# Reordering of the attention prologue, the last attention tile, and the soft-MoE tail across PE, ACT, DVE and Pool

A Trainium2 kernel in raw Bass, reviewed for correctness before it was run.

## The reference

~~~python
import numpy as np
import jax
import jax.numpy as jnp
def _softmax(x, axis=-1):
    return jax.nn.softmax(x, axis=axis)
def _gelu(x):
    return jax.nn.gelu(x, approximate=True)
def _silu(x):
    return jax.nn.silu(x)
def _sigmoid(x):
    return jax.nn.sigmoid(x)
def _layernorm(x, axis=-1, eps=1e-05):
    m = jnp.mean(x, axis=axis, keepdims=True)
    v = jnp.var(x, axis=axis, keepdims=True)
    return (x - m) / jnp.sqrt(v + eps)
def _scatter_add(tgt, idx, src, axis=0):
    return tgt.at[idx].add(src)
def _segment_sum(src, seg, n):
    return jax.ops.segment_sum(src, seg, n)
kernel_name = 'mk_xattn_ffn_d1_seqx_r8_d5d75f'
def setup_inputs(seed: int=0):
    np.random.seed(seed)
    _w = jnp.asarray
    def _rec_inputs():
        import jax
        import jax.numpy as jnp
        _rk = jax.random.key(seed)
        x = -0.0002928 + 1 * jax.random.normal(jax.random.fold_in(_rk, 1), (8, 56, 128), jnp.float32)
        _lenS = 56 - jax.random.randint(jax.random.fold_in(_rk, 7), (8,), 0, max(1, 56 // 4) + 1, jnp.int32)
        _lenS2 = 1500 - jax.random.randint(jax.random.fold_in(_rk, 8), (8,), 0, max(1, 1500 // 4) + 1, jnp.int32)
        _ctx_1024P = jax.random.normal(jax.random.fold_in(_rk, 11), (8, 16, 128), jnp.float32)
        _ctx_1024c = jax.random.dirichlet(jax.random.fold_in(_rk, 511), 0.3 * jnp.ones((16,), jnp.float32), (8, 1500))
        _ctx_1024t = jnp.einsum('bsk,bkd->bsd', _ctx_1024c, _ctx_1024P)
        _ctx_1024t = _ctx_1024t * jax.lax.rsqrt(jnp.mean(jnp.square(_ctx_1024t)) + 1e-12) * 0.953939
        ctx_1024 = -1.39393e-06 + 0.999914 * (_ctx_1024t + 0.3 * jax.random.normal(jax.random.fold_in(_rk, 611), (8, 1500, 128), jnp.float32))
        return (x, ctx_1024)
    x, ctx_1024 = _rec_inputs()
    def _L0_xattn_setup():
        import jax, jax.numpy as jnp
        import numpy as np
        HEADS = 16
        DIM_HEAD = 64
        QUERY_DIM = 128
        INNER = HEADS * DIM_HEAD
        SCALE = DIM_HEAD ** (-0.5)
        key = jax.random.key(seed)
        ks = jax.random.split(key, 6)
        B, N, M = (2, 256, 256)
        x = jax.random.normal(ks[0], (B, N, QUERY_DIM), dtype=jnp.float32)
        context = jax.random.normal(ks[1], (B, M, QUERY_DIM), dtype=jnp.float32)
        s = QUERY_DIM ** (-0.5)
        Wq = jax.random.normal(ks[2], (QUERY_DIM, INNER), dtype=jnp.float32) * s
        Wk = jax.random.normal(ks[3], (QUERY_DIM, INNER), dtype=jnp.float32) * s
        Wv = jax.random.normal(ks[4], (QUERY_DIM, INNER), dtype=jnp.float32) * s
        Wo = jax.random.normal(ks[5], (INNER, QUERY_DIM), dtype=jnp.float32) * INNER ** (-0.5)
        return {'x': x, 'context': context, 'Wq': Wq, 'Wk': Wk, 'Wv': Wv, 'Wo': Wo}
    _L0_xattn_all = _L0_xattn_setup()
    _L0_xattn_in = {k: v for k, v in _L0_xattn_all.items() if k in ('Wq', 'Wk', 'Wv', 'Wo')}
    del _L0_xattn_all
    def _L0_ffn_setup():
        import jax, jax.numpy as jnp
        import numpy as np
        T, Z, D_DIM = (8, 256, 128)
        N_EXP, P_SLOT, H = (64, 32, 128)
        LN_EPS = 1e-05
        key = jax.random.key(seed)
        k = jax.random.split(key, 5)
        s = 0.02
        return {'x': jax.random.normal(k[0], (T, Z, D_DIM), dtype=jnp.float32), 'phi_w': jax.random.normal(k[1], (N_EXP * P_SLOT, D_DIM), dtype=jnp.float32) * s, 'phi_b': jax.random.normal(k[2], (N_EXP * P_SLOT,), dtype=jnp.float32) * s, 'expert_w': jax.random.normal(k[3], (N_EXP, D_DIM, H), dtype=jnp.float32) * s, 'expert_b': jax.random.normal(k[4], (N_EXP, H), dtype=jnp.float32) * s}
    _L0_ffn_all = _L0_ffn_setup()
    _L0_ffn_in = {k: v for k, v in _L0_ffn_all.items() if k in ('phi_w', 'phi_b', 'expert_w', 'expert_b')}
    del _L0_ffn_all
    return {'x': x, 'ctx_1024': ctx_1024, 'L0_xattn_Wq': _L0_xattn_in['Wq'], 'L0_xattn_Wk': _L0_xattn_in['Wk'], 'L0_xattn_Wv': _L0_xattn_in['Wv'], 'L0_xattn_Wo': _L0_xattn_in['Wo'], 'L0_ffn_phi_w': _L0_ffn_in['phi_w'], 'L0_ffn_phi_b': _L0_ffn_in['phi_b'], 'L0_ffn_expert_w': _L0_ffn_in['expert_w'], 'L0_ffn_expert_b': _L0_ffn_in['expert_b']}
def reference(x, ctx_1024, L0_xattn_Wq, L0_xattn_Wk, L0_xattn_Wv, L0_xattn_Wo, L0_ffn_phi_w, L0_ffn_phi_b, L0_ffn_expert_w, L0_ffn_expert_b):
    import jax
    import jax.numpy as jnp
    def _L0_xattn_ref(x, context, Wq, Wk, Wv, Wo):
        import jax, jax.numpy as jnp
        import numpy as np
        HEADS = 16
        DIM_HEAD = 64
        QUERY_DIM = 128
        INNER = HEADS * DIM_HEAD
        SCALE = DIM_HEAD ** (-0.5)
        B, N, _ = x.shape
        M = context.shape[1]
        q = (x @ Wq).reshape(B, N, HEADS, DIM_HEAD)
        k = (context @ Wk).reshape(B, M, HEADS, DIM_HEAD)
        v = (context @ Wv).reshape(B, M, HEADS, DIM_HEAD)
        sim = jnp.einsum('bihd,bjhd->bhij', q, k) * SCALE
        attn = jax.nn.softmax(sim, axis=-1)
        out = jnp.einsum('bhij,bjhd->bihd', attn, v)
        out = out.reshape(B, N, INNER)
        return out @ Wo
    def _L0_ffn_ref(x, phi_w, phi_b, expert_w, expert_b):
        import jax, jax.numpy as jnp
        import numpy as np
        T, Z, D_DIM = (8, 256, 128)
        N_EXP, P_SLOT, H = (64, 32, 128)
        LN_EPS = 1e-05
        t, z, d = x.shape
        n = expert_w.shape[0]
        p = phi_w.shape[0] // n
        logits = (jnp.einsum('tzd,ed->tze', x, phi_w) + phi_b).reshape(t, z, n, p)
        D = jax.nn.softmax(logits, axis=3)
        C = jax.nn.softmax(logits, axis=2)
        X_tilde = jnp.einsum('tznp,tzd->npd', D, x)
        X_tilde = jnp.clip(X_tilde, -33000.0, 65000.0)
        mu = jnp.mean(X_tilde, axis=-1, keepdims=True)
        var = jnp.mean(jnp.square(X_tilde - mu), axis=-1, keepdims=True)
        X_tilde = (X_tilde - mu) * jax.lax.rsqrt(var + LN_EPS)
        X_tilde = jnp.tanh(X_tilde)
        Y_tilde = jnp.einsum('npd,ndH->npH', X_tilde, expert_w) + expert_b[:, None, :]
        Y = jnp.einsum('tznp,npH->tzH', C, Y_tilde)
        return Y
    x = x + _L0_xattn_ref(_layernorm(x, axis=-1), ctx_1024, L0_xattn_Wq, L0_xattn_Wk, L0_xattn_Wv, L0_xattn_Wo)
    x = x + _L0_ffn_ref(_layernorm(x, axis=-1), L0_ffn_phi_w, L0_ffn_phi_b, L0_ffn_expert_w, L0_ffn_expert_b)
    return x
_drawn_inputs = setup_inputs
def setup_inputs(seed=0):
    import zlib
    import numpy as np
    out = dict(_drawn_inputs(seed))
    spreads = {}
    factors = {'L0_ffn_phi_w': 2.776, 'L0_ffn_phi_b': 29.937}
    for name, (base, spread) in spreads.items():
        noise = np.random.default_rng([zlib.crc32(name.encode()), seed]).standard_normal(out[name].shape)
        drawn = base * np.exp(spread * noise) if base else spread * noise
        out[name] = jnp.asarray(drawn.astype(out[name].dtype))
    for name, factor in factors.items():
        out[name] = (out[name] * factor).astype(out[name].dtype)
    return out
~~~

## The kernel before

This version passed the check below.

Parts that the change does not touch are left out, as marked.

~~~python
from contextlib import ExitStack
import concourse.bass as bass
from concourse import mybir
F32 = mybir.dt.float32
F32R = mybir.dt.float32r
ALU = mybir.AluOpType
ACT = mybir.ActivationFunctionType
AX = mybir.AxisListType
def xattn_softmoe_kernel(
    nc: bass.Bass,
    x: bass.AP,
    ctx_1024: bass.AP,
    Wq: bass.AP,
    Wk: bass.AP,
    Wv: bass.AP,
    Wo: bass.AP,
    phi_w: bass.AP,
    phi_b: bass.AP,
    expert_w: bass.AP,
    expert_b: bass.AP,
    out: bass.AP,
):
    B, T, D = x.shape
    M = ctx_1024.shape[1]
    INNER = Wq.shape[1]
    DH = 64
    HEADS = INNER // DH
    ROWS = HEADS * T
    NT = ROWS // 128
    NC = 12
    CK = M // NC
    KB = 3
    KW = M // KB
    CPB = NC // KB
    PAIRS = B // 2
    PT = 2 * T
    TOK = B * T
    EPS = 1e-5
    SCALE = DH ** -0.5
    N_EXP, _, H = expert_w.shape
    SLOTS = phi_w.shape[0]
    P_SLOT = SLOTS // N_EXP
    NS = SLOTS // 128
    EPT = 128 // P_SLOT
    NQ = TOK // PT
    LC = SLOTS // 512
    BW = 256
    BR = SLOTS // BW
    assert ROWS == NT * 128 and NT == 7 and M == NC * CK and KW <= 512 and D == 128
    GROUPS = ((0, 3), (3, 7))
# ... lines 51 to 54 left out
    with ExitStack() as ctx:
        def sem(name):
            return ctx.enter_context(nc.semaphore(name))
        def sb(name, shape, dt=F32):
            return ctx.enter_context(nc.sbuf_tensor(name, shape, dt))
        scores = ctx.enter_context(nc.psum_tensor("scores", [128, KB, 512], F32))
        turned = ctx.enter_context(nc.psum_tensor("turned", [128, 2, 512], F32))
        acc = ctx.enter_context(nc.psum_tensor("acc", [128, 512], F32))
        misc = ctx.enter_context(nc.psum_tensor("misc", [128, 2, 512], F32))
# ... lines 64 to 91 left out
        TILE = nbytes([1, NC, 128])
# ... lines 93 to 260 left out
        RING = (T0, T1, S1, S2)
        LOGIT_BANKS = ((M0, M1, M0, M1), (M1, M0, M1, M0), (M0, M1, M1, S1), RING)
        SLOT_BANKS = (S0, ACC, M1, M0)
# ... lines 264 to 267 left out
        LAST = PAIRS - 1
        HALF = SLOTS // 2
        OUT_BANKS = (M0, S0, ACC)
        PARTS = ((0, LAST - 1), (LAST - 1, LAST), (LAST, NQ))
        block = ctx.enter_context(nc.Block())
        @block.sync
        def _(sp):
            sp.dma_start(x_sb[:, :, :], x_v).then_inc(x_in, 16)
            for k in range(KB):
                chunks = slice(CPB * k, CPB * k + CPB)
                sp.dma_start(ctx_raw[:, chunks, :], ctx_v[0][:, chunks, :]).then_inc(ctx0_in[k], 16)
            def load_ctx(b):
                sp.wait_ge(ctxT_pe, KB * b)
# ... lines 281 to 302 left out
        def _(pool):
# ... lines 304 to 312 left out
            gp.tensor_tensor(pick[:, :], ident[:, 0:BR], ident[:, 32:32 + BR], ALU.add).then_inc(pick_ready, 1)
            def split_ctx(b, a, first=False):
                if first:
                    for k in range(KB):
# ... lines 317 to 320 left out
                gp.tensor_tensor(ctx_nh[a][:, :, :].rearrange("p j d -> p (j d)"),
                                 ctx_raw[:, :, :].rearrange("p j d -> p (j d)"),
                                 zero[0:CK, :].broadcast_to([CK, NC * D]), ALU.add).then_inc(nat_hi, 1)
                pool.wait_ge(nat_hi, b + 1)
                gp.tensor_tensor(ctx_nl[a][:, :, :], ctx_raw[:, :, :],
# ... lines 326 to 349 left out
            def dispatch_shift(q):
                pool.wait_ge(dmax_dve, q + 1)
                gp.tensor_tensor(by_expert(disp[q]), by_expert(logit[q]),
                                 dmax[q][:, :].unsqueeze(2).broadcast_to([PT, N_EXP, P_SLOT]),
                                 ALU.subtract).then_inc(dsub_pool, 1)
            def dispatch_scale(q):
                pool.wait_ge(drec_dve, q + 1)
                gp.tensor_tensor(by_expert(disp[q]), by_expert(disp[q]),
                                 dsum[q][:, :].unsqueeze(2).broadcast_to([PT, N_EXP, P_SLOT]),
                                 ALU.mult).then_inc(disp_pool, 1)
            def combine_scale(q, end=SLOTS):
                pool.wait_ge(crec_dve, q + 1)
                part = comb[q][:, 0:end].rearrange("p (n s) -> p n s", s=P_SLOT)
# ... lines 363 to 383 left out
            def slot_root(r):
                pool.wait_ge(var_dve, r + 1)
                gp.tensor_tensor(xt_rs[:, 4 * r:4 * r + 4], xt_var[:, 4 * r:4 * r + 4], neghalf[:, 0:4],
                                 ALU.pow).then_inc(rs_pool, 1)
            dispatch_shift(0)
            root(2, 2, LAST)
            dispatch_scale(0)
            combine_scale(0)
            dispatch_shift(1)
            dispatch_scale(1)
            dispatch_shift(2)
            root(3, LAST, NQ)
            combine_shift(2)
            dispatch_scale(2)
            combine_scale(1)
            slot_root(0)
            combine_shift(LAST)
            slot_root(1)
            slot_root(2)
            slot_root(3)
            combine_scale(2, HALF)
            combine_scale(LAST, HALF)
        @block.tensor
        def _(pe):
            mm = nc.tensor.matmul
            tr = nc.tensor.transpose
            def turn_ctx(b, k, m, first=False):
                if first:
                    pe.wait_ge(ctx0_in[k], 16)
                else:
                    pe.wait_ge(ctx_in, 16 * b)
                for c in range(CPB):
                    last = tr(misc[:, m, CK * c:CK * c + CK], ctx_raw[:, CPB * k + c, :], ident[0:CK, 0:CK])
                last.then_inc(ctxT_pe, 1)
            def make_qk(i, r, m):
                for c in range(4):
                    last = mm(misc[:, m, PT * c:PT * c + PT], wqk[:, 4 * r + c, :],
                              xnT[:, bass.ds(i * PT, PT)], start=True, stop=True)
                last.then_inc(qk_pe, 1)
            def turn_weight(w, half, k):
# ... lines 424 to 426 left out
                last.then_inc(setup_pe, 1)
            def head_products(wT, right, r, k):
                p = DH * (r % 2)
                for c in range(4):
# ... lines 431 to 439 left out
            pe.wait_ge(xn_ready, 1)
            for q in range(NQ):
                last = tr(bank(ACC)[:, PT * q:PT * q + PT], xn[:, q, :], ident[0:PT, 0:PT])
            last.then_inc(setup_pe, 1)
            turn_ctx(0, 1, 0, first=True)
            pe.wait_ge(wk_in, 16)
            turn_weight(wk_sb, 0, S2)
            turn_weight(wk_sb, 1, T0)
            pe.wait_ge(ctxT_lo, 1)
            turn_ctx(0, 2, 1, first=True)
            pe.wait_ge(setup_dve, 3)
            head_products(wqT, wkT, 0, T1)
            head_products(wqT, wkT, 1, ACC)
            pe.wait_ge(setup_act, 3)
            pe.wait_ge(setup_dve, 4)
            pe.wait_ge(ctxT_lo, 2)
            make_qk(0, 0, 0)
            def make_scores(g, a, t):
                wait(pe, exp_act, g)
                rows = slice(128 * t, 128 * t + 128)
                hi = qk_h[a][:, :, :].rearrange("p h t -> p (h t)")[:, rows]
                lo = qk_l[a][:, :, :].rearrange("p h t -> p (h t)")[:, rows]
                for k in range(KB):
                    o = scores[:, k, 0:KW]
                    keys = slice(KW * k, KW * k + KW)
                    mm(o, hi, ctx_th[a][:, keys], start=True, stop=False)
                    mm(o, hi, ctx_tl[a][:, keys], start=False, stop=False)
                    mm(o, lo, ctx_th[a][:, keys], start=False, stop=True).then_inc(scores_pe, 1)
            def turn_probs(g, u, k):
                m = (KB * u + k) % 2
                wait(pe, pT_lo, KB * g + k - 1)
                if k == 0:
                    pe.wait_ge(exp_act, g + 1)
                for c in range(CPB):
                    j = CPB * k + c
                    last = tr(turned[0:CK, m, 128 * c:128 * c + 128], prob[u][:, CK * j:CK * j + CK],
                              ident[:, :])
                last.then_inc(turned_pe, 1)
            def context_product(b, a, grp, chunks):
                t0, t1 = GROUPS[grp]
                o = acc[:, 0:128 * (t1 - t0)].rearrange("p (t r) -> p t r", r=128)
                if chunks[0] == 0:
                    pe.wait_ge(pT_lo, KB * (b * NT + t1))
                    pe.wait_ge(ctx_nat, b + 1)
                    wait(pe, oT_dve, b * 2 + grp)
                for j in chunks:
                    hi, lo = pT_h[0:CK, t0:t1, j, :], pT_l[0:CK, t0:t1, j, :]
                    mm(o, ctx_nh[a][:, j, :], hi, start=(j == 0), stop=False)
                    mm(o, ctx_nh[a][:, j, :], lo, start=False, stop=False)
                    last = mm(o, ctx_nl[a][:, j, :], hi, start=False, stop=(j == NC - 1))
                if chunks[-1] == NC - 1:
                    last.then_inc(pv_pe, 1)
            def spread_rden(a, grp, m):
                t0, t1 = GROUPS[grp]
                for t in range(t0, t1):
                    last = tr(misc[:, m, 128 * (t - t0):128 * (t - t0) + 128],
                              rden[:, a * NT + t:a * NT + t + 1].broadcast_to([128, 128]), ident[:, :])
                last.then_inc(rbc_pe, 1)
            def project(r):
# ... lines 499 to 515 left out
            def logits(q, c):
                o = bank(LOGIT_BANKS[q][c])[0:PT, :]
                mm(o, x2nT[:, PT * q:PT * q + PT], phiT[:, 512 * c:512 * c + 512], start=True, stop=False)
                for e in range(512 // BW):
                    row = 512 // BW * c + e
                    last = mm(o[:, BW * e:BW * e + BW], pick[:, row:row + 1].broadcast_to([128, PT]),
                              b_hl[:, :], start=False, stop=(e == 512 // BW - 1))
                last.then_inc(logit_pe, 1)
            def early(a, t, mid):
# ... lines 525 to 543 left out
                if at_ == (0, 4, True):
                    pe.wait_ge(ctxT_lo, KB * (b + 1) + 1)
                    turn_x2n(1, 0, 2, M1)
                if at_ == (0, 5, True):
                    pe.wait_ge(ctxT_lo, KB * (b + 1) + 2)
                    pe.wait_ge(phi_cp, 4)
                    pe.wait_ge(x2nT_act, 1)
# ... lines 551 to 553 left out
                if at_ == (0, 6, True):
                    pe.wait_ge(ctxT_lo, KB * (b + 1) + 3)
                    logits(0, 1)
                if at_ == (1, 0, True):
# ... lines 558 to 571 left out
                if at_ == (1, 3, True):
                    pe.wait_ge(logit_act, LC + 1)
                    logits(1, 2)
                if at_ == (1, 3, False):
                    pe.wait_ge(logit_act, LC + 2)
                    logits(1, 3)
# ... lines 578 to 580 left out
                if at_ == (1, 5, True):
                    pe.wait_ge(logit_act, 2 * LC)
                    pe.wait_ge(x2nT_act, 2)
                    logits(2, 0)
                if at_ == (1, 5, False):
                    logits(2, 1)
                if at_ == (1, 6, True):
                    pe.wait_ge(logit_act, 2 * LC + 2)
                    logits(2, 2)
            def half(i, a, first=False, last=False):
                b = i * 2 + a
                ending = isinstance(i, int) and i == LAST
                for t in range(NT):
                    g = b * NT + t
                    before = not (first and t == 0)
                    u = (a + t + 1) % 2
                    if t == 0:
                        pe.wait_ge(ctxT_lo, KB * (b + 1))
                        if a == 1:
                            pe.wait_ge(qkb_lo, i + 1)
                    if a == 0:
                        pe.wait_ge(qk_lo, i * 4 + rounds_of_qk(t))
                    make_scores(g, a, t)
                    if before:
                        turn_probs(g - 1, u, 0)
                        turn_probs(g - 1, u, 1)
                    if ending:
                        early(a, t, True)
                    if first:
                        if t == 0:
                            make_qk(0, 1, 1)
                            pe.wait_ge(setup_act, 3)
                            head_products(wqT, wkT, 2, T0)
                            head_products(wqT, wkT, 3, T1)
                            pe.wait_ge(wvo_in, 32)
                            turn_weight(wv_sb, 0, ACC)
                            pe.wait_ge(setup_act, 4)
                            pe.wait_ge(setup_dve, 5)
                            pe.wait_ge(qk_lo, 1)
                            make_qk(0, 2, 0)
                        if t == 1:
                            pe.wait_ge(setup_act, 5)
                            turn_weight(wv_sb, 1, ACC)
                            pe.wait_ge(qk_lo, 2)
                            make_qk(0, 3, 1)
                        if t == 2:
                            pe.wait_ge(setup_dve, 6)
                            head_products(wvT, wo_sb, 0, ACC)
                            pe.wait_ge(qk_lo, 3)
                            head_products(wvT, wo_sb, 2, M0)
                            pe.wait_ge(qk_lo, 4)
                            turn_ctx(1, 0, 1)
                        if t == 3:
                            pe.wait_ge(setup_act, 6)
                            head_products(wvT, wo_sb, 1, ACC)
                            pe.wait_ge(setup_dve, 7)
                            turn_ctx(1, 1, 0)
                            pe.wait_ge(ctxT_lo, KB + 1)
                            head_products(wvT, wo_sb, 3, M1)
                        if t == 4:
                            pe.wait_ge(setup_dve, 8)
                            turn_ctx(1, 2, 1)
                    if 1 <= t <= 3 and not first:
                        share = (b - 1, 1 - a, 1, range(4 * t - 4, 4 * t))
                    elif t >= 4 and last:
                        share = (b, a, 0, range(4 * t - 16, 4 * t - 12))
                    elif t >= 4:
                        share = (b, a, 0, range(3 * t - 12, 3 * t - 9))
                    elif t == 0 and not first:
                        share = (b - 1, 1 - a, 0, range(9, NC))
                    else:
                        share = None
                    if first and t == 4:
                        pe.wait_ge(setup_act, 7)
                    if share:
                        context_product(*share[0:3], share[3][0:-1])
# ... lines 657 to 660 left out
                    if a == 1 and t == 0 and not last:
                        wait(pe, y_act, i)
                        pe.wait_ge(ctxT_lo, KB * b + 2)
                        make_qk(i + 1, 0, 0)
                    if t == 1 and not first:
# ... lines 666 to 670 left out
                    if 2 <= t <= 4 and not last and not first:
                        k = t - 2
                        if k == 2:
                            pe.wait_ge(ctxT_lo, KB * (b + 1) + 1)
                        elif k == 1:
                            wait(pe, rbc_act, b * 2)
# ... lines 677 to 683 left out
                    if a == 1 and 4 <= t <= 6 and not last:
                        if t < 6:
                            pe.wait_ge(ctxT_lo, KB * (b + 1) + (t - 2))
                        else:
                            pe.wait_ge(qk_lo, (i + 1) * 4 + 2)
                        make_qk(i + 1, t - 3, (t - 3) % 2)
                    if a == 0 and t == 5 and not first:
                        pe.wait_ge(oT_dve, b * 2)
                        pe.wait_ge(ctxT_lo, KB * (b + 1) + 2)
                        if ending:
                            pe.wait_ge(logit_act, 1)
                        project(0)
                    if t == 6:
# ... lines 697 to 699 left out
                        if a == 0:
                            pe.wait_ge(ctxT_lo, KB * (b + 1) + 3)
                            if ending:
                                pe.wait_ge(logit_act, 2)
# ... lines 704 to 736 left out
                    for c in range(4):
                        k = 4 * r + c
                        last = tr(bank(RING[r])[:, PT * c:PT * c + PT], comb[q][:, 128 * k:128 * k + 128],
                                  ident[0:PT, 0:PT])
                    last.then_inc(combT_pe, 1)
            G = B * NT
            turn_probs(G - 1, 1, 0)
            turn_probs(G - 1, 1, 1)
            pe.wait_ge(logit_act, 2 * LC + 3)
            pe.wait_ge(rden_dve, 2 * B)
            spread_rden(1, 1, 1)
            turn_probs(G - 1, 1, 2)
            logits(2, 3)
            context_product(B - 1, 1, 1, range(NC))
            pe.wait_ge(oT_dve, 2 * B)
            project(0)
            project(1).then_inc(y_pe, 1)
            pe.wait_ge(disp_pool, 1)
            slots_in(0, 0)
            pe.wait_ge(y_act, PAIRS)
            turn_y(LAST, NQ, M0)
            slots_in(0, 1)
            pe.wait_ge(rbc_act, 2 * B)
            slots_in(0, 2)
            turn_x2n(3, LAST, NQ, M0)
            pe.wait_ge(x2nT_act, 3)
            pe.wait_ge(logit_act, 3 * LC)
# ... lines 764 to 837 left out
        def _(act):
# ... lines 839 to 843 left out
            nc.scalar.activation(lnvar[:, :], lnvar[:, :], ACT.Sqrt).then_inc(ln_std, 1)
            def copy_out(n, dst, k, scale=None):
                act.wait_ge(setup_pe, n)
                if scale:
                    return nc.scalar.mul(dst, blocks4(bank(k)), scale).then_inc(setup_act, 1)
                return nc.scalar.copy(dst, blocks4(bank(k))).then_inc(setup_act, 1)
            def hi_ctx(b, a, k, m):
                act.wait_ge(ctxT_pe, KB * b + (k + 1))
                nc.scalar.copy(ctx_th[a][:, KW * k:KW * k + KW], misc[:, m, 0:KW]).then_inc(ctxT_hi, 1)
            def hi_qk(i, r, m):
                act.wait_ge(qk_pe, i * 4 + (r + 1))
                if r == 0:
# ... lines 856 to 858 left out
                nc.scalar.copy(qk_h[0][:, 4 * r:4 * r + 4, :], both[:, 0]).then_inc(qk_hi, 1)
            def hi_probs(g, u, t, k):
                act.wait_ge(turned_pe, KB * g + (k + 1))
                nc.scalar.copy(pT_h[0:CK, t, CPB * k:CPB * k + CPB, :],
                               turned[0:CK, (KB * u + k) % 2, :].rearrange("p (c r) -> p c r", c=CPB)
                               ).then_inc(pT_hi, 1)
            def exp_tile(g, u, a, t):
                act.wait_ge(negmax_dve, g + 1)
                nc.scalar.activation(prob[u][:, :].rearrange("p (k w) -> p k w", k=KB), scores[:, :, 0:KW],
                                     ACT.Exp, bias=negmax[:, u:u + 1],
                                     accum_out=den[:, a * NT + t:a * NT + t + 1]).then_inc(exp_act, 1)
            def copy_rbc(n, grp, m):
                act.wait_ge(rbc_pe, n)
                wait(act, oT_dve, n - 1)
# ... lines 873 to 877 left out
            def copy_phi(n, k):
                act.wait_ge(phi_pe, n + 1)
                nc.scalar.copy(phiT[:, 512 * n:512 * n + 512], bank(k)).then_inc(phi_cp, 1)
            def copy_x2nT(n, q0, q1, k):
                act.wait_ge(x2nT_pe, n)
                nc.scalar.copy(x2nT[:, PT * q0:PT * q1], bank(k)[:, 0:PT * (q1 - q0)]).then_inc(x2nT_act, 1)
# ... lines 884 to 895 left out
            def last_dispatch_exp(c):
                cols = slice(512 * c, 512 * c + 512)
                act.wait_ge(last_dsub, c + 1)
                nc.scalar.activation(disp[LAST][:, cols], disp[LAST][:, cols], ACT.Exp).then_inc(last_dexp, 1)
            def combine_exp(q):
                if q >= 2:
                    act.wait_ge(csub_pool, q - 1)
# ... lines 903 to 905 left out
            def early(a, t, mid):
# ... lines 907 to 925 left out
                if at_ == (1, 2, True):
                    copy_logits(1, 0)
                if at_ == (1, 2, False):
                    copy_logits(1, 1)
                    dispatch_exp(0)
                if at_ == (1, 3, True):
                    copy_logits(1, 2)
                if at_ == (1, 3, False):
                    copy_logits(1, 3)
                if at_ == (1, 4, False):
                    combine_exp(0)
                if at_ == (1, 4, True):
                    copy_x2nT(2, 2, LAST, M1)
                if at_ == (1, 5, True):
                    copy_logits(2, 0)
                if at_ == (1, 5, False):
                    copy_logits(2, 1)
                if at_ == (1, 6, True):
                    copy_logits(2, 2)
            def half(i, a, first=False, last=False):
                b = i * 2 + a
                ending = isinstance(i, int) and i == LAST
                for t in range(NT):
                    g = b * NT + t
                    u = (a + t) % 2
                    before = not (first and t == 0)
                    if before:
                        hi_probs(g - 1, 1 - u, (t - 1) % NT, 0)
                    exp_tile(g, u, a, t)
                    if ending:
                        early(a, t, True)
                    if before:
                        hi_probs(g - 1, 1 - u, (t - 1) % NT, 1)
                        hi_probs(g - 1, 1 - u, (t - 1) % NT, 2)
                    if first:
                        if t == 0:
                            hi_qk(0, 1, 1)
                            copy_out(8, wqk[:, 8:16:2, :], T0, SCALE)
                            copy_out(10, wvT[:, 0:4, :], ACC)
                            hi_qk(0, 2, 0)
                        if t == 1:
                            hi_qk(0, 3, 1)
                        if t == 2:
                            copy_out(12, wvo[:, 0:8:2, :], ACC)
                            hi_ctx(1, 1, 0, 1)
                        if t == 3:
                            copy_out(14, wvo[:, 1:8:2, :], ACC)
                            hi_ctx(1, 1, 1, 0)
                        if t == 4:
                            hi_ctx(1, 1, 2, 1)
                    if a == 1 and t == 0 and not last:
                        hi_qk(i + 1, 0, 0)
                    if t == 1 and not first:
                        copy_rbc(b * 2, 1, a)
                    if 2 <= t <= 4 and not last and not first:
                        hi_ctx(b + 1, 1 - a, t - 2, (t - 1 + a) % 2)
                    if a == 1 and 4 <= t <= 6 and not last:
                        hi_qk(i + 1, t - 3, (t - 3) % 2)
                    if t == 6:
                        if a == 0 and not first:
                            copy_y(i - 1)
                        copy_rbc(b * 2 + 1, 0, 1 - a)
                    if ending:
                        early(a, t, False)
            copy_out(2, wqT[:, 4:8, :], S1)
            hi_ctx(0, 0, 0, 1)
            hi_ctx(0, 0, 1, 0)
            copy_out(5, wkT[:, 4:8, :], T0)
            hi_ctx(0, 0, 2, 1)
            copy_out(6, wqk[:, 0:8:2, :], T1, SCALE)
            hi_qk(0, 0, 0)
            half(0, 0, first=True)
            half(0, 1)
            with act.Fori(1, LAST) as i:
                half(i, 0)
                half(i, 1)
            half(LAST, 0)
            half(LAST, 1, last=True)
            G = B * NT
            hi_probs(G - 1, 1, NT - 1, 0)
            hi_probs(G - 1, 1, NT - 1, 1)
            copy_rbc(2 * B, 1, 1)
            hi_probs(G - 1, 1, NT - 1, 2)
            copy_logits(2, 3)
            dispatch_exp(1)
            combine_exp(1)
            copy_y(LAST)
            dispatch_exp(2)
            copy_x2nT(3, LAST, NQ, M0)
            copy_logits(3, 0)
            copy_logits(3, 1)
            copy_logits(3, 2)
            last_dispatch_exp(0)
            copy_logits(3, 3)
            last_dispatch_exp(1)
            combine_exp(2)
            last_dispatch_exp(2)
            last_dispatch_exp(3)
            copy_combT(0)
            copy_combT(1)
            def tanh_slots(r):
                act.wait_ge(nb_dve, r + 1)
                for k in range(4 * r, 4 * r + 4):
                    nc.scalar.activation(xt[:, k, :], xt[:, k, :], ACT.Tanh, bias=xt_nb[:, k:k + 1],
                                         scale=xt_rs[:, k:k + 1]).then_inc(tanh_act, 1)
            def copy_xtT(r):
                act.wait_ge(xtT_pe, r + 1)
                nc.scalar.copy(xtT[:, 4 * r:4 * r + 4, :], blocks4(bank(RING[r]))).then_inc(xtT_act, 1)
            def copy_y2(part):
                q0, q1 = PARTS[part]
                act.wait_ge(y2_pe, part + 1)
# ... lines 1037 to 1039 left out
            copy_xtT(0)
            combine_exp(LAST)
            tanh_slots(1)
            copy_xtT(1)
# ... lines 1044 to 1053 left out
        def _(dve):
# ... lines 1055 to 1078 left out
            layernorm_apply(0, x_sb, xn, 0, NQ, xn_ready)
            def copy_out(n, dst, k, scale=None):
                dve.wait_ge(setup_pe, n)
                if scale:
                    return v.tensor_scalar(dst, blocks4(bank(k)), scale, None, ALU.mult).then_inc(setup_dve, 1)
                return v.tensor_copy(dst, blocks4(bank(k))).then_inc(setup_dve, 1)
            def lo_ctx(b, a, k, m):
                dve.wait_ge(ctxT_hi, KB * b + (k + 1))
                cols = slice(KW * k, KW * k + KW)
                v.tensor_tensor(ctx_tl[a][:, cols], misc[:, m, 0:KW], ctx_th[a][:, cols].bitcast(F32),
                                ALU.subtract).then_inc(ctxT_lo, 1)
            def lo_qk(i, r, m):
                dve.wait_ge(qk_hi, i * 4 + (r + 1))
                both = misc[:, m, 0:4 * PT].rearrange("p (h b t) -> p b h t", h=4, b=2)
# ... lines 1093 to 1103 left out
            def lo_probs(g, u, t, k):
                dve.wait_ge(pT_hi, KB * g + (k + 1))
                dst = slice(CPB * k, CPB * k + CPB)
                v.tensor_tensor(pT_l[0:CK, t, dst, :],
                                turned[0:CK, (KB * u + k) % 2, :].rearrange("p (c r) -> p c r", c=CPB),
                                pT_h[0:CK, t, dst, :].bitcast(F32), ALU.subtract).then_inc(pT_lo, 1)
            def invert(g, a, grp):
                t0, t1 = GROUPS[grp]
                dve.wait_ge(exp_act, g)
                v.reciprocal(rden[:, a * NT + t0:a * NT + t1], den[:, a * NT + t0:a * NT + t1]
                             ).then_inc(rden_dve, 1)
            def normalise(n, a, grp):
                dve.wait_ge(rbc_act, n)
                dve.wait_ge(pv_pe, n)
# ... lines 1118 to 1132 left out
            def dispatch_max(q):
                dve.wait_ge(logit_act, LC * (q + 1))
                v.tensor_reduce(dmax[q][:, :], by_expert(logit[q][:, :]), AX.X, ALU.max).then_inc(dmax_dve, 1)
            def combine_max(q):
                dve.wait_ge(logit_act, LC * (q + 1))
                v.tensor_reduce(cmax[q][:, :], by_slot(logit[q][:, :]), AX.X, ALU.max).then_inc(cmax_dve, 1)
# ... lines 1139 to 1144 left out
            def dispatch_sum(q):
# ... lines 1146 to 1148 left out
                v.reciprocal(dsum[q][:, :], dsum[q][:, :]).then_inc(drec_dve, 1)
            def combine_sum(q):
                dve.wait_ge(cexp_act, q + 1)
                v.tensor_reduce(csum[q][:, :], by_slot(comb[q][:, :]), AX.X, ALU.add).then_inc(csum_dve, 1)
                dve.wait_ge(csum_dve, q + 1)
                v.reciprocal(csum[q][:, :], csum[q][:, :]).then_inc(crec_dve, 1)
            EPB = N_EXP // LC
# ... lines 1156 to 1175 left out
            def early(a, t):
# ... lines 1177 to 1182 left out
                if (a, t) == (1, 2):
                    residual(2, 2, LAST, M0)
                    combine_max(0)
                if (a, t) == (1, 3):
                    layernorm_apply(2, x_sb, x2n, 2, LAST, x2n_dve)
# ... lines 1188 to 1190 left out
                if (a, t) == (1, 5):
                    combine_sum(0)
                if (a, t) == (1, 6):
                    dispatch_max(1)
            def half(i, a, first=False, last=False):
                b = i * 2 + a
                ending = isinstance(i, int) and i == LAST
                for t in range(NT):
                    g = b * NT + t
                    u = (a + t) % 2
                    row_max(g, u)
                    if not (first and t == 0):
                        lo_probs(g - 1, 1 - u, (t - 1) % NT, 0)
                    if a == 0 and t == 0 and not first:
                        lo_qk(i, 3, 1)
                    if a == 1 and t == 1 and not last:
                        lo_qk(i + 1, 0, 0)
                    if 3 <= t <= 5 and not last and not first:
                        lo_ctx(b + 1, 1 - a, t - 3, (t - 2 + a) % 2)
                    if a == 1 and 5 <= t <= 6 and not last:
                        lo_qk(i + 1, t - 4, (t - 4) % 2)
                    if ending:
                        early(a, t)
                    if not (first and t == 0):
                        lo_probs(g - 1, 1 - u, (t - 1) % NT, 1)
                        lo_probs(g - 1, 1 - u, (t - 1) % NT, 2)
                    if first:
                        if t == 0:
                            lo_qk(0, 1, 1)
                            copy_out(9, wqk[:, 9:16:2, :], T1, SCALE)
                            lo_qk(0, 2, 0)
                        if t == 1:
                            copy_out(11, wvT[:, 4:8, :], ACC)
                            lo_qk(0, 3, 1)
                        if t == 2:
                            copy_out(13, wvo[:, 8:16:2, :], M0)
                            lo_ctx(1, 1, 0, 1)
                        if t == 3:
                            lo_ctx(1, 1, 1, 0)
                            copy_out(15, wvo[:, 9:16:2, :], M1)
                        if t == 4:
                            lo_ctx(1, 1, 2, 1)
                    if t == 0 and not first:
                        normalise(b * 2 - 1, 1 - a, 0)
                        invert(b * NT, 1 - a, 1)
                    if t == 3 and not first:
                        normalise(b * 2, 1 - a, 1)
                    if t == 5:
                        invert(b * NT + 3, a, 0)
            copy_out(1, wqT[:, 0:4, :], S0)
            lo_ctx(0, 0, 0, 1)
            dve.wait_ge(setup_pe, 3)
            v.tensor_copy(xnT[:, :], bank(ACC)[:, 0:TOK]).then_inc(setup_dve, 1)
            lo_ctx(0, 0, 1, 0)
            copy_out(4, wkT[:, 0:4, :], S2)
            lo_ctx(0, 0, 2, 1)
            copy_out(7, wqk[:, 1:8:2, :], ACC, SCALE)
            lo_qk(0, 0, 0)
            half(0, 0, first=True)
            half(0, 1)
            with dve.Fori(1, LAST) as i:
                half(i, 0)
                half(i, 1)
            half(LAST, 0)
            half(LAST, 1, last=True)
            G = B * NT
            invert(G, 1, 1)
            lo_probs(G - 1, 1, NT - 1, 0)
            lo_probs(G - 1, 1, NT - 1, 1)
            normalise(2 * B - 1, 1, 0)
            lo_probs(G - 1, 1, NT - 1, 2)
            combine_max(1)
            combine_shift(1)
            dispatch_sum(1)
            normalise(2 * B, 1, 1)
            dispatch_max(2)
            combine_max(2)
            residual(3, LAST, NQ, M0)
            layernorm_apply(3, x_sb, x2n, LAST, NQ, x2n_dve)
            dispatch_sum(2)
            def slot_stats(r):
                ks = slice(4 * r, 4 * r + 4)
                dve.wait_ge(xt_pe, r + 1)
                v.tensor_scalar(xt[:, ks, :], blocks4(bank(SLOT_BANKS[r])), -33000.0, 65000.0,
                                ALU.max, ALU.min).then_inc(clip_dve, 1)
                dve.wait_ge(clip_dve, r + 1)
                for k in range(4 * r, 4 * r + 4):
                    s = v.bn_stats(xt_st[:, k, :], xt[:, k, :])
                s.then_inc(stat_dve, 1)
                dve.wait_ge(stat_dve, r + 1)
                for k in range(4 * r, 4 * r + 4):
                    s = v.bn_aggr(xt_mv[:, k, :], xt_st[:, k, :])
# ... lines 1283 to 1289 left out
                                       ALU.mult, ALU.mult).then_inc(nb_dve, 1)
            def add_expert_bias(r):
                dve.wait_ge(yt_pe, r + 1)
                v.tensor_tensor(yt[:, 4 * r:4 * r + 4, :], blocks4(bank(SLOT_BANKS[r])),
                                eb[:, 4 * r:4 * r + 4, :], ALU.add).then_inc(yt_dve, 1)
            def combine_scale_upper(q):
                dve.wait_ge(crec_dve, q + 1)
                upper = by_expert(comb[q][:, HALF:])
                v.tensor_tensor(upper, upper, csum[q][:, :].unsqueeze(1).broadcast_to([PT, N_EXP // 2, P_SLOT]),
                                ALU.mult).then_inc(comb_dve, 1)
            last_shift(0)
            last_shift(1)
            combine_sum(1)
            last_scale(0)
            last_shift(2)
            last_scale(1)
            last_shift(3)
            slot_stats(0)
            combine_max(LAST)
            slot_bias(0)
            last_scale(2)
            last_scale(3)
            slot_stats(1)
            dve.wait_ge(eb_in, 16 * EPT)
            add_expert_bias(0)
# ... lines 1315 to 1319 left out
            slot_bias(3)
            combine_sum(2)
            combine_scale_upper(2)
            add_expert_bias(2)
            combine_sum(LAST)
            combine_scale_upper(LAST)
            add_expert_bias(3)
# ... lines 1327 to 1331 left out
_INS = ['x', 'ctx_1024', 'L0_xattn_Wq', 'L0_xattn_Wk', 'L0_xattn_Wv', 'L0_xattn_Wo',
        'L0_ffn_phi_w', 'L0_ffn_phi_b', 'L0_ffn_expert_w', 'L0_ffn_expert_b']
_OUTS = [((8, 56, 128), 'float32')]
def kernel(**inputs):
# ... lines 1336 to 1341 left out
    for name in _INS:
        a = _np.ascontiguousarray(inputs[name])
        arrays[f"in_{name}_dram"] = a
        args.append(nc.dram_tensor(f"in_{name}_dram", a.shape, _mybir.dt.from_np(a.dtype), kind="ExternalInput").ap())
    for i, (shape, dtype) in enumerate(_OUTS):
        dt = _mybir.dt.from_np(_np.dtype(dtype))
        args.append(nc.dram_tensor(f"out_{i}_dram", shape, dt, kind="ExternalOutput").ap())
# ... lines 1349 to 1353 left out
~~~

## The change

The change shortens serial stretches at both ends of the kernel without altering the arithmetic. In the prologue, the third head product and the second query-key round are issued before the first scores. At the end of attention, the last context product starts bank by bank as `pT_lo` advances, and `logits(2, 3)` follows it. In the tail, tokens of the last quarter reach `x2nT` sooner, and `combine_sum(1)` and `combine_scale(1)` run earlier, while the quarter-2 combine work (`combine_max(2)`, `combine_shift(2)`, `combine_exp(2)`) moves later.

~~~diff
--- before.py
+++ after.py
@@ -392,11 +392,11 @@
             dispatch_shift(1)
             dispatch_scale(1)
             dispatch_shift(2)
             root(3, LAST, NQ)
+            combine_scale(1)
+            dispatch_scale(2)
             combine_shift(2)
-            dispatch_scale(2)
-            combine_scale(1)
             slot_root(0)
             combine_shift(LAST)
             slot_root(1)
             slot_root(2)
@@ -449,12 +449,16 @@
             turn_ctx(0, 2, 1, first=True)
             pe.wait_ge(setup_dve, 3)
             head_products(wqT, wkT, 0, T1)
             head_products(wqT, wkT, 1, ACC)
+            pe.wait_ge(setup_act, 2)
+            head_products(wqT, wkT, 2, T0)
             pe.wait_ge(setup_act, 3)
             pe.wait_ge(setup_dve, 4)
             pe.wait_ge(ctxT_lo, 2)
             make_qk(0, 0, 0)
+            pe.wait_ge(ctxT_lo, 3)
+            make_qk(0, 1, 1)
             def make_scores(g, a, t):
                 wait(pe, exp_act, g)
                 rows = slice(128 * t, 128 * t + 128)
                 hi = qk_h[a][:, :, :].rearrange("p h t -> p (h t)")[:, rows]
@@ -474,16 +478,19 @@
                     j = CPB * k + c
                     last = tr(turned[0:CK, m, 128 * c:128 * c + 128], prob[u][:, CK * j:CK * j + CK],
                               ident[:, :])
                 last.then_inc(turned_pe, 1)
-            def context_product(b, a, grp, chunks):
+            def context_product(b, a, grp, chunks, by_bank=False):
                 t0, t1 = GROUPS[grp]
                 o = acc[:, 0:128 * (t1 - t0)].rearrange("p (t r) -> p t r", r=128)
                 if chunks[0] == 0:
-                    pe.wait_ge(pT_lo, KB * (b * NT + t1))
+                    if not by_bank:
+                        pe.wait_ge(pT_lo, KB * (b * NT + t1))
                     pe.wait_ge(ctx_nat, b + 1)
                     wait(pe, oT_dve, b * 2 + grp)
                 for j in chunks:
+                    if by_bank and j % CPB == 0:
+                        pe.wait_ge(pT_lo, KB * (b * NT + t1 - 1) + j // CPB + 1)
                     hi, lo = pT_h[0:CK, t0:t1, j, :], pT_l[0:CK, t0:t1, j, :]
                     mm(o, ctx_nh[a][:, j, :], hi, start=(j == 0), stop=False)
                     mm(o, ctx_nh[a][:, j, :], lo, start=False, stop=False)
                     last = mm(o, ctx_nl[a][:, j, :], hi, start=False, stop=(j == NC - 1))
@@ -607,11 +614,8 @@
                     if ending:
                         early(a, t, True)
                     if first:
                         if t == 0:
-                            make_qk(0, 1, 1)
-                            pe.wait_ge(setup_act, 3)
-                            head_products(wqT, wkT, 2, T0)
                             head_products(wqT, wkT, 3, T1)
                             pe.wait_ge(wvo_in, 32)
                             turn_weight(wv_sb, 0, ACC)
                             pe.wait_ge(setup_act, 4)
@@ -745,10 +749,11 @@
             pe.wait_ge(logit_act, 2 * LC + 3)
             pe.wait_ge(rden_dve, 2 * B)
             spread_rden(1, 1, 1)
             turn_probs(G - 1, 1, 2)
+            context_product(B - 1, 1, 1, range(CPB), by_bank=True)
+            context_product(B - 1, 1, 1, range(CPB, NC), by_bank=True)
             logits(2, 3)
-            context_product(B - 1, 1, 1, range(NC))
             pe.wait_ge(oT_dve, 2 * B)
             project(0)
             project(1).then_inc(y_pe, 1)
             pe.wait_ge(disp_pool, 1)
@@ -958,10 +963,8 @@
                         hi_probs(g - 1, 1 - u, (t - 1) % NT, 1)
                         hi_probs(g - 1, 1 - u, (t - 1) % NT, 2)
                     if first:
                         if t == 0:
-                            hi_qk(0, 1, 1)
-                            copy_out(8, wqk[:, 8:16:2, :], T0, SCALE)
                             copy_out(10, wvT[:, 0:4, :], ACC)
                             hi_qk(0, 2, 0)
                         if t == 1:
                             hi_qk(0, 3, 1)
@@ -993,8 +996,10 @@
             copy_out(5, wkT[:, 4:8, :], T0)
             hi_ctx(0, 0, 2, 1)
             copy_out(6, wqk[:, 0:8:2, :], T1, SCALE)
             hi_qk(0, 0, 0)
+            hi_qk(0, 1, 1)
+            copy_out(8, wqk[:, 8:16:2, :], T0, SCALE)
             half(0, 0, first=True)
             half(0, 1)
             with act.Fori(1, LAST) as i:
                 half(i, 0)
@@ -1003,25 +1008,25 @@
             half(LAST, 1, last=True)
             G = B * NT
             hi_probs(G - 1, 1, NT - 1, 0)
             hi_probs(G - 1, 1, NT - 1, 1)
+            hi_probs(G - 1, 1, NT - 1, 2)
             copy_rbc(2 * B, 1, 1)
-            hi_probs(G - 1, 1, NT - 1, 2)
             copy_logits(2, 3)
             dispatch_exp(1)
             combine_exp(1)
             copy_y(LAST)
+            copy_x2nT(3, LAST, NQ, M0)
             dispatch_exp(2)
-            copy_x2nT(3, LAST, NQ, M0)
             copy_logits(3, 0)
             copy_logits(3, 1)
             copy_logits(3, 2)
             last_dispatch_exp(0)
             copy_logits(3, 3)
             last_dispatch_exp(1)
-            combine_exp(2)
             last_dispatch_exp(2)
             last_dispatch_exp(3)
+            combine_exp(2)
             copy_combT(0)
             copy_combT(1)
             def tanh_slots(r):
                 act.wait_ge(nb_dve, r + 1)
@@ -1215,9 +1220,8 @@
                         lo_probs(g - 1, 1 - u, (t - 1) % NT, 1)
                         lo_probs(g - 1, 1 - u, (t - 1) % NT, 2)
                     if first:
                         if t == 0:
-                            lo_qk(0, 1, 1)
                             copy_out(9, wqk[:, 9:16:2, :], T1, SCALE)
                             lo_qk(0, 2, 0)
                         if t == 1:
                             copy_out(11, wvT[:, 4:8, :], ACC)
@@ -1245,8 +1249,9 @@
             copy_out(4, wkT[:, 0:4, :], S2)
             lo_ctx(0, 0, 2, 1)
             copy_out(7, wqk[:, 1:8:2, :], ACC, SCALE)
             lo_qk(0, 0, 0)
+            lo_qk(0, 1, 1)
             half(0, 0, first=True)
             half(0, 1)
             with dve.Fori(1, LAST) as i:
                 half(i, 0)
@@ -1254,20 +1259,21 @@
             half(LAST, 0)
             half(LAST, 1, last=True)
             G = B * NT
             invert(G, 1, 1)
+            normalise(2 * B - 1, 1, 0)
             lo_probs(G - 1, 1, NT - 1, 0)
             lo_probs(G - 1, 1, NT - 1, 1)
-            normalise(2 * B - 1, 1, 0)
             lo_probs(G - 1, 1, NT - 1, 2)
             combine_max(1)
             combine_shift(1)
             dispatch_sum(1)
             normalise(2 * B, 1, 1)
             dispatch_max(2)
-            combine_max(2)
+            combine_sum(1)
             residual(3, LAST, NQ, M0)
             layernorm_apply(3, x_sb, x2n, LAST, NQ, x2n_dve)
+            combine_max(2)
             dispatch_sum(2)
             def slot_stats(r):
                 ks = slice(4 * r, 4 * r + 4)
                 dve.wait_ge(xt_pe, r + 1)
@@ -1298,9 +1304,8 @@
                 v.tensor_tensor(upper, upper, csum[q][:, :].unsqueeze(1).broadcast_to([PT, N_EXP // 2, P_SLOT]),
                                 ALU.mult).then_inc(comb_dve, 1)
             last_shift(0)
             last_shift(1)
-            combine_sum(1)
             last_scale(0)
             last_shift(2)
             last_scale(1)
             last_shift(3)
~~~

## The check

The check is the build for the chip, then a run in the instruction-level simulator with its race detector on. The run must end, and the outputs must be finite and agree with the reference within bounds. The ways it can end:

A. it passes
B. a data race: two accesses to the same memory (SBUF, PSUM or DRAM) that nothing orders, a PSUM bank conflict among them
C. a semaphore race: a wait that different increments can meet, or an increment or clear that is not ordered with a wait and can change what the wait sees
D. deadlock or hang: instructions wait on each other for ever, whether the build finds the cycle, the simulator stops, or the run times out
E. NaN or inf turns up in an output or on the way
F. wrong values: finite, but they differ from the reference by more than the check allows
G. a read of memory that was never written or still holds another tile's data, or an access out of bounds
H. the build refuses the kernel: no space, an operand or instruction that the hardware rules do not allow, or a check of the builder such as low-precision accumulation
I. the chip stops the program with an error

## The review, before the run

**Prologue counts.** The `setup_pe` order is unchanged: head product 2 is still increment 8 and head product 3 is still 9. On ACT, copies 2, 5, 6, 8 give `setup_act` 1 to 4 in the same order.

**Bank T0.** `head_products(wqT, wkT, 2, T0)` overwrites the turned Wk half read by `copy_out(5, ..., T0)`, which is `setup_act` 2. The new wait is exactly 2. It also covers `wkT[4:8]`, and `wqT[4:8]` is `setup_act` 1.

Head product 3 on T1 needs `setup_act` 3, which is still waited on before `make_qk(0, 0, 0)`. `turn_probs(0, ...)` reuses T0 and T1 after the kept waits `setup_act` 4 and `setup_dve` 5.

**Bank M1.** `make_qk(0, 1, 1)` replaces context chunk 2. Its last reader is `lo_ctx(0, 0, 2, 1)`, which makes `ctxT_lo` 3, and the new wait is 3. It reads `wqk` blocks 4 to 7, complete at `setup_act` 3 and `setup_dve` 4, both waited on. The `qk_pe`, `qk_hi` and `qk_lo` sequences keep their order on every engine. No consumer sits ahead of its producer.

**By-bank context product.** With b=7 and t1=7, the waits are 3·55+1, +2 and +3, that is 166, 167 and 168. `lo_probs(55, ..., k)` makes 166+k and covers chunks 4k to 4k+3. Earlier tiles of the group are complete by 165.

`start` and `stop` fall on j=0 and j=11 across the two calls, so `pv_pe` rises once. ACC is protected by `wait(pe, oT_dve, 15)`.

**End of attention, cycle check.**
- `normalise(15)` needs `pv_pe` 15 and `rbc_act` 15. Both come from t=6 of the last half (`range(4 * t - 16, 4 * t - 12)` ends at 12), so running it before `lo_probs(55, 0)` is safe.
- ACT's `hi_probs` 2 needs `turned_pe` 168. PE needs `pT_lo` 166, `rden_dve` 16 and `logit_act` 11 for that, none of which depends on `copy_rbc(16)`.
- `logits(2, 3)` now follows `pT_lo` 168. DVE needs its result only at `dispatch_sum(1)`, after all `lo_probs`. Bank S1 is free because `turn_probs(G - 1, 1, 0)` waited for `exp_act` 56.

**Tail, cycle check.**
- `combine_sum(1)` needs `cexp_act` 2. ACT issues `combine_exp(1)` before `copy_y(LAST)`, and its input comes from DVE's earlier `combine_shift(1)`.
- `copy_x2nT(3)` needs PE, DVE `layernorm_apply(3)` and Pool `root(3)`. Pool reaches `root(3)` after `dispatch_shift(2)`, which needs only `dispatch_max(2)`. Nothing on that path needs `dispatch_exp(2)`.
- Pool `combine_scale(1)` needs `crec_dve` 2, then `dispatch_scale(2)` needs `drec_dve` 3, then `combine_shift(2)` needs `combine_max(2)`. DVE supplies them as `combine_sum(1)`, `combine_max(2)`, `dispatch_sum(2)`.
- `last_dispatch_exp(2)` and `(3)` need `last_shift(2)` and `(3)`, far ahead of `combine_sum(2)`. Delaying `combine_exp(2)` closes no loop.

Each counter that the moved calls raise keeps one incrementing engine and its order, so no wait can be met by the wrong increment.

**PSUM collisions.** The Trainium skill's page "PSUM — Partial Sum Buffer" says different engines must not touch one bank and quadrant together. Every moved PE write has a wait covering the bank's last ACT or DVE reader, as shown above.

**Least trusted place.** Buffer overlays in the omitted allocation lines. Formerly `disp_pool` 3 implied that Pool's `combine_shift(2)` had finished reading `logit[2]`; now it does not. The tile at risk is `xt`, written by `slot_stats(0)` after `xt_pe` 1. If `xt` shared bytes with `logit[2]`, that would be a race.

`combT`, `xtT` and `yt` remain safe, since their writers follow ACT's `combine_exp(2)`, which waits for `csub_pool`. The other lost implications touch no visible shared bytes.

**Numerics and shapes.** Operands and accumulation order are unchanged, and no new uninitialised read appears.

Chances: A 86%, B 7%, C 1%, D 3%, E 0.5%, F 1%, G 1%, H 0.4%, I 0.1%.
Forecast: A

## The result

The version passed the check.

## Which parts matter

Each of these was run through the same check:

- the change without its part at lines 396 to 457 (from `combine_shift(2)`) of the kernel before: deadlocked ("DeadlockException: Deadlock detected! / simulate(): machine quiescent with 33 timeline(s) still parked — deadlock: /   core 0 I-143: parked on SemWait { wait: SyncWait { sync_type: semaphore, id: 121, ant_name: Some("ctxT_pe"), wait_mode: sem_ge_reg, wait_value: None, wait_reg: Some("SP_tmp_140") }, receive_overhead_ns: 0 }")
- the change without its part at lines 611 to 963 (from `make_qk(0, 1, 1)`) of the kernel before: failed with a data race ("PsumBankConflict: PSUM bank conflict (core 0): PE WRITE(misc) and the earlier Activation READ(misc) both use PSUM bank 7, partitions 0-31, and nothing orders them: the earlier instruction is Activation instruction #15 and engine PE is only synchronized with Activation instructions through #13. Two engines may not access one 2048-byte PSUM bank within the same 32-partition quadrant at the same time, reads included and whether or not their bytes overlap (here partitions 0-127 on Activation and 0-127 on PE): the bank is one single-ported RAM per partition a")

## Why

**The prologue move hangs together across three engines.** `make_qk(0, 1, 1)` and `head_products(wqT, wkT, 2, T0)` left the first trip of `half` on PE. `hi_qk(0, 1, 1)` and `copy_out(8, ...)` left it on ACT, and `lo_qk(0, 1, 1)` left it on DVE. Each call now stands before `half(0, 0, first=True)`, so `setup_pe`, `setup_act`, `qk_pe`, `qk_hi` and `qk_lo` still rise in the old order. Two runs show that these pieces belong together.

**Without the PE additions (and the Pool reorder in the same part) it deadlocked.**
- PE then issues `make_qk(0, 0, 0)` before `half`. Its next `make_qk` is `make_qk(0, 2, 0)`, which stands after `pe.wait_ge(setup_act, 4)`.
- On ACT, `hi_qk(0, 1, 1)` comes first and waits for `qk_pe` 2. Only after it comes `copy_out(8, ...)`, the fourth `setup_act`.
- So ACT waits for PE and PE cannot get past its wait on ACT.

The tool line names a parked SP wait on `ctxT_pe`, which fits as a consequence. The cycle itself is read from the code. The run says nothing about the Pool order taken alone.

**With the old PE and ACT calls left in `half` as well, it failed on PSUM bank 7.** If banks follow the allocation order, bank 7 is the second bank of `misc`. PE writes `make_qk(0, 1, 1)` there in the prologue and again in the first trip, and nothing in the lines shown makes the second write wait for `hi_qk(0, 1, 1)`. The earlier ACT readers of that bank precede `copy_out(6, ...)`, which PE awaits as `setup_act` 3. The left-out part also held the by-bank calls of `context_product`, but the message points at `misc`.

**Bank T0.** `pe.wait_ge(setup_act, 2)` orders head product 2 after `copy_out(5, wkT[:, 4:8, :], T0)`. That copy both frees the bank and completes the operand. The preceding `setup_dve` 3 does not imply it, because DVE only depends on ACT through `hi_ctx(0, 0, 1, 0)`, which comes before that copy. Dropping the wait would open a race (not run).

**Bank M1 in the prologue.** The last reader of context chunk 2 is `lo_ctx(0, 0, 2, 1)`. It stands before `copy_out(7, ...)` on DVE, so `setup_dve` 4 already covers it, and `ctxT_lo` 3 states the same order directly.

**The by-bank product.** The last `pT_lo` value is 3·56 = 168. With b = 7 and t1 = 7 the waits are 166, 167 and 168, one per four chunks, matching `lo_probs(G - 1, 1, NT - 1, k)`. Using t1 in place of t1 − 1 would ask for up to 171 and never return (not run). `start` and `stop` still fall on chunks 0 and 11, so there is one accumulation group and one `pv_pe`.

**The end of attention.** `normalise(2 * B - 1, 1, 0)` waits, in the lines shown, for `pv_pe` 15 and `rbc_act` 15, both produced in the last half, so it may precede the final `lo_probs`. ACT's third `hi_probs` needs `turned_pe` 168, which PE reaches without `copy_rbc(2 * B, 1, 1)`.

**The tail.** On Pool, `combine_scale(1)`, `dispatch_scale(2)` and `combine_shift(2)` need `combine_sum(1)`, `dispatch_sum(2)` and `combine_max(2)` on DVE. In the lines shown, none of the three waits on those Pool steps; the body of `combine_shift` and the first lines of `dispatch_sum` are left out.

**Not settled.** No run isolates the tail reorders or the by-bank product. The buffer overlays lie in left-out lines. For them the pass shows that, in the whole version, the race detector found no conflict and the outputs agreed with the reference. No timing is shown.

## On a chip

The pass is one simulator run, and it shows neither the time gained nor the chip's own arithmetic. The Trainium skill's ScalarE page reports measured errors of up to 165 ULP for `exp` on trn2, for inputs in [1,2), and nothing shown tells how closely the simulator follows that or the float32r products.

## The review in hindsight

The forecast of A was right. The deciding step was to follow each moved call on every engine: "The `qk_pe`, `qk_hi` and `qk_lo` sequences keep their order on every engine", together with the reader named for each reused bank. The two part-removed runs fail in that area: once when PE lacks the early `make_qk(0, 1, 1)`, and once when the old copies remain.

One point can be added to a step that was right. For bank M1 the review names `ctxT_lo` 3. `setup_dve` 4, awaited before `make_qk(0, 0, 0)`, is raised by `copy_out(7, ...)`, which DVE issues after `lo_ctx(0, 0, 2, 1)`, so the order already held. The overlay doubt over `xt` and `logit[2]` could not be closed from the lines shown, and the review stated it as such.

## What to carry to other kernels

When a producer is hoisted across a section boundary, check where its consumers stand on every other engine and that the old calls are gone. Here a missing producer gave a deadlock and a leftover duplicate gave a PSUM bank conflict. For each hoisted PSUM write, name the last access to that bank on each other engine and the wait that covers it. For a wait split into steps, compare its largest value with the total number of increments.
